# A change to a kernel

A Trainium2 kernel in raw Bass. Each change is traced through the code before it is run; then its result is given, and at the end why.

## The inputs

From the reference program:

~~~python
kernel_name = 'mk_flamingo_gated_d4_seqx_r8_b0d937'
~~~

The reference program's inputs, by name, type and shape:

~~~text
x: float32 [4, 256, 256]
ctx_1024: float32 [4, 256, 128]
g_xattn: float32 [4]
g_ffn: float32 [4]
L0_xattn_in_proj_w: float32 [256, 128]
L0_xattn_conv_w: float32 [256, 4]
L0_xattn_conv_b: float32 [256]
L0_xattn_x_proj_w: float32 [40, 256]
L0_xattn_dt_proj_w: float32 [256, 8]
L0_xattn_dt_proj_b: float32 [256]
L0_xattn_A_log: float32 [256, 16]
L0_xattn_D: float32 [256]
L0_ffn_w_gate: float32 [1024, 256]
L0_ffn_w_up: float32 [1024, 256]
L0_ffn_w_down: float32 [256, 1024]
L1_xattn_Wq: float32 [256, 2048]
L1_xattn_Wk: float32 [128, 2048]
L1_xattn_Wv: float32 [128, 2048]
L1_xattn_Wo: float32 [2048, 256]
L1_xattn_gq: float32 [128]
L1_xattn_gk: float32 [128]
L1_ffn_gate_w: float32 [16, 256]
L1_ffn_expert_gate_up: float32 [16, 352, 256]
L1_ffn_expert_down: float32 [16, 256, 176]
L1_ffn_shared_gate_up: float32 [1408, 256]
L1_ffn_shared_down: float32 [256, 704]
L1_ffn_shared_gate_vec: float32 [1, 256]
L2_xattn_Wq: float32 [128, 128]
L2_xattn_bq: float32 [128]
L2_xattn_Wk: float32 [128, 128]
L2_xattn_bk: float32 [128]
L2_ffn_W1: float32 [1024, 256]
L2_ffn_W2: float32 [256, 1024]
L2_ffn_W3: float32 [1024, 256]
L3_xattn_Wq: float32 [128, 128]
L3_xattn_bq: float32 [128]
L3_xattn_Wk: float32 [128, 128]
L3_xattn_bk: float32 [128]
L3_ffn_gate_weight: float32 [8, 256]
L3_ffn_gate_up_weights: float32 [8, 352, 256]
L3_ffn_down_weights: float32 [8, 256, 176]
L3_ffn_shared_gate_up: float32 [704, 256]
L3_ffn_shared_down: float32 [256, 352]
~~~

## The kernel

This version passes the check below. Parts that the changes do not touch are left out, as marked.

~~~python
def flamingo_kernel(nc, dram, out):
    import concourse.bass as bass
    from concourse import mybir
    from contextlib import ExitStack
    f32, bf16, f32r = mybir.dt.float32, mybir.dt.bfloat16, mybir.dt.float32r
    ALU, ACT = mybir.AluOpType, mybir.ActivationFunctionType
    AX = mybir.AxisListType.X
    P = 128
    DM, TOK, HALF = 256, 1024, 512
    NT, TH = TOK // P, HALF // P
    KC = DM // P
    NS = 16
    HEADS = 16
    HEADS2 = 2 * HEADS
# ... lines 15 to 37 left out
    xn = [place("fixed", f"x_norm{h}", [P, TH, DM]) for h in range(2)]
# ... lines 39 to 55 left out
    epsc = place("fixed", "eps_col", [P, 1])
# ... lines 57 to 64 left out
    scratch = place("fixed", "scratch", [P, 64])
    qs = [place("fixed", f"q_scales{h}", [P, 8 * TH]) for h in range(2)]
    qt = [place("fixed", f"q_tile_scales{i}", [P, 4]) for i in range(2)]
    at["A1"] = at["A2"] = at["fixed"]
    wq = place("A1", "a1_wq", [P, KC, HEADS * P])
    at["WK"] = at["A1"]
    wk = place("A1", "a1_wk", [P, HEADS * P])
    wvo = place("A1", "a1_wvo", [P, HEADS, DM])
# ... lines 73 to 76 left out
    at["B"] = max(at["A1"], at["A2"])
# ... lines 78 to 98 left out
    hst0 = place("Bm", "m_h", [P, 2, HALF])
    hC = [place("Bm", f"m_hC{i}", [P, 2, HALF]) for i in range(2)]
    bcs = [place("Bm", f"m_bc_split{h}", [96, HALF], bf16) for h in range(2)]
    zinv = place("Bm", "m_inv1", [P, 2, HALF])
    hst = [hst0, zinv]
    XW = 96 + 8
    dts = zinv[96:XW, 0, :]
    m_in = place("Bm", "m_in_w", [P, DM])
    m_xw = place("Bm", "m_x_w", [P, 2, XW])
    m_dtw = place("Bm", "m_dtw", [XW, DM])
    zr, zb = ([place("Bm", f"m_z_{n}{h}", [P, TH]) for h in range(2)] for n in ("scale", "bias"))
    xq = [place("Bf", f"q_x{h}", [P, TH, DM], bf16) for h in range(2)]
    xqa = place("Bf", "q_xa", [P, TH, DM])
    xqT = [place("Bf", f"q_xT{h}", [P, KC, HALF], bf16) for h in range(2)]
    sg0 = [place("Bf", f"q_sg{i}", [P, I0]) for i in range(2)]
    h0 = [place("Bf", f"q_h{i}", [P, I0]) for i in range(2)]
    h0a = [place("Bf", f"q_ha{i}", [P, I0]) for i in range(2)]
    hq = place("Bf", "q_hq", [P, I0], bf16)
    hqT = place("Bf", "q_hqT", [P, I0 // P, P], bf16)
    at["W"] = max(at["B1"], at["B3"], at["Bm"], at["Bf"])
    at["W0"] = at["Wd"] = at["W1"] = at["W2"] = at["W4"] = at["W"]
    w0q = [place("W0", f"w0_quant{i}", [P, KC * I0], bf16) for i in range(3)]
    w_values = place("Wd", "w_abs_values", [P, KC * I0])
    wvT = place("W0", "a1_wvT", [P, HEADS // 2, P])
    sel_bc = place("W0", "sel_bc", [96, 2 * NS, P], bf16)
    wo = place("W0", "a1_wo", [P, HEADS // 2, DM])
    du = [du0, place("W0", "m_du1", [P, 2, HALF])]
    Pm = [place("W1", f"a_P{i}", [P, TH, DM]) for i in range(2)]
    PT = place("W1", "a_PT", [P, 2, HALF])
    qh, ql = ([place("W1", f"a_qT_{n}{i}", [P, HALF], f32r) for i in range(2)] for n in ("hi", "lo"))
    kh, kl = (place("W1", f"a_kT_{n}", [P, HALF], f32r) for n in ("hi", "lo"))
    ah, al = (place("W1", f"a_AC_{n}", [P, HALF], f32r) for n in ("hi", "lo"))
    qsq = place("W1", "a_qsq", [P, HALF])
    ksq = qsq
    xTa = [place("W1", f"a_xT_{n}1", [P, KC, HALF], f32r) for n in ("hi", "lo")]
    rk, rks, rqs, nb, mx, rs, ri = (place("W1", f"a_{n}", [P, TH]) for n in
                                    ("rk", "k_sum", "q_sum", "neg_max", "max", "row_sum", "row_inv"))
    rq = [place("W1", f"a_rq{i}", [P, TH]) for i in range(2)]
    rks0, rk0 = (place("W1", f"a_{n}0", [P, 4 * TH]) for n in ("k_sum", "rk"))
    KB = HEADS2 - TH + 1
    ktok = [place("B1a", f"a_k_tok{i}", [P, TH, 4, P]) for i in range(2)]
    voh, vol = ([place("B1a", f"a_wvo_{n}{i}", [P, DM], f32r) for i in range(2)] for n in ("hi", "lo"))
    at["B1a"] = max(at["B1a"], at["Bf"])
    wkh = place("B1a", "a_wk_hi", [P, HEADS * P], f32r)
    wkl = place("WK", "a_wk_lo", [P, HEADS * P], f32r)
    ch, cl = (place("B1a", f"a_ctxT_{n}", [P, TOK], f32r) for n in ("hi", "lo"))
    AQ = KC * P
    awh, awl = ([place(r, f"a_w_{n}{i}", [P, AQ], f32r) for i, r in enumerate(rs_)] for n, rs_ in (("hi", ("B1a", "B1a")), ("lo", ("B1a", "W1"))))
    assert at["B1a"] <= at["B1"]
    sg = [place("W2", f"f_silu{i}", [P, HALF]) for i in range(2)]
    hh, hl = ([place("W2", f"f_h_{n}{i}", [P, HALF], f32r) for i in range(2)] for n in ("hi", "lo"))
    wgh, wgl = ([place("W2", f"f_wgu_{n}{i}", [P, GU], f32r) for i in range(2)] for n in ("hi", "lo"))
    wdh, wdl = ([place("W2", f"f_wd_{n}{i}", [P, DM], f32r) for i in range(3)] for n in ("hi", "lo"))
    wrh, wrl = (place("W2", f"r_w_{n}", [P, KC, 32], f32r) for n in ("hi", "lo"))
    cmb = place("W2", "r_combine", [P, TH, 96], bf16)
    cmbT = [place("W2", f"r_combine_T{i}", [96, HALF], bf16) for i in range(2)]
    xTl1 = place("W2", "x_norm_T1_lo", [P, KC, HALF], f32r)
    rl = place("W2", "r_logits", [P, TH, 24])
    rp = place("W2", "r_probs", [P, TH, 24])
    rr = place("W2", "r_replaced", [P, TH, 24])
    rt = place("W2", "r_top", [P, TH, 8])
    rw = place("W2", "r_weights", [P, TH, 24])
    rc = place("W2", "r_columns", [P, 4, TH])
    aP = place("W2", "am_P", [P, DM])
    am = place("W2", "am_cols", [P, 8])
    at["W3"] = at["W2"]
    aqk = [place("W2", f"am_{n}", [P, HALF]) for n in "qk"]
# ... lines 166 to 171 left out
    ps = stack.enter_context(nc.psum_tensor("psum", [P, 8, 512], f32))
    psb = ps[:, :, :].bitcast(bf16)
    sems = {}
    def S(name):
        if name not in sems:
            sems[name] = stack.enter_context(nc.semaphore(name))
        return sems[name]
# ... lines 179 to 194 left out
    ORDER = ["M", "F0", "A1", "F"]
# ... lines 196 to 214 left out
    gate_col = {"M": 0, "F0": 4, "A1": 1, "F1": 5, "A2": 2, "F2": 6, "A3": 3, "F3": 7}
    ln_index = {s: i + 1 for i, s in enumerate([(b, h) for b in ("M", "F0", "A1", "F1") for h in range(2)])}
    for l in (2, 3):
        for h in range(2):
            ln_index[(f"A{l}", h)] = len(ln_index) + 1
# ... lines 220 to 228 left out
    def put_norm(p, l, h, d=1):
        put(p, "stats", (f"F{l}", h))
        put(p + d, "normalise", (f"F{l}", h))
# ... lines 232 to 237 left out
    def put_attention(p, l, h, d=1):
        put(p - 1, "residual", l - 1, h)
        put(p, "stats", (f"A{l}", h))
        put(p + 2 * d, "normalise", (f"A{l}", h))
# ... lines 242 to 268 left out
    put(2 * FIRST[5] + 3, "residual", 3, 0)
    bank7 = [w for p in sorted(beside) for w in beside[p] if w[0] in ("xT", "logits", "cmbT", "map", "mix", "aT", "apply")]
    VALUE_AT = [2 * v for v in range(HEADS // 2)] + [NS + 6 + v for v in range(HEADS // 2)]
# ... lines 272 to 277 left out
    def _(sp):
        reached = 0
        for name, dst, step, group in LOADS:
            if step > reached:
# ... lines 282 to 285 left out
                elif step == 0.5:
                    sp.wait_ge(S("wvo_copied"), HEADS // 2)
# ... lines 288 to 292 left out
            full = tuple(slice(None) for _ in dst.shape)
# ... lines 294 to 299 left out
    def _(pe):
        mm = nc.tensor.matmul
        def transpose_norm(h, s, banks=(2, 3)):
            pe.wait_ge(S("ln_done"), ln_index[s])
            for c in range(KC):
                for t in range(TH):
                    last = nc.tensor.transpose(ps[:, banks[c], t * P:(t + 1) * P], xn[h][:, t, c * P:(c + 1) * P], ident[:, :])
            last.then_inc(S("xT_psum"), 1)
        def mm3(out, wh, wl, xh, xl, start, stop, **kw):
            mm(out, wh, xh, start=start, stop=False, **kw)
            mm(out, wh, xl, start=False, stop=False, **kw)
            return mm(out, wl, xh, start=False, stop=stop, **kw)
        def ssm(k):
# ... lines 313 to 346 left out
            for g in range(2 * NS + 1):
# ... lines 348 to 359 left out
                if g in VALUE_AT:
                    v = VALUE_AT.index(g)
                    if v == HEADS // 2:
# ... lines 363 to 368 left out
                    mm(ps[:, 4 + v % 2, 0:DM], wvT[:, v % (HEADS // 2), :], wo[:, v % (HEADS // 2), :], start=True, stop=True).then_inc(S("wvo_psum"), 1)
# ... lines 370 to 374 left out
                if g == NS + 2:
                    pe.wait_ge(S("wvo_copied"), HEADS // 2)
                    output(0).then_inc(S("m_out"), 1)
                if g == NS + 15:
                    loaded(pe, "identb")
                    pe.wait_ge(S("wvo_copied"), HEADS - 1)
# ... lines 381 to 389 left out
        def ffn0(k, m_output):
# ... lines 391 to 426 left out
            for t in range(NT + 3):
# ... lines 428 to 432 left out
                if t == 0:
                    pe.wait_ge(S("wvo_copied"), HEADS)
                    pe.wait_ge(S("q_xT"), 1)
                    m_output(1).then_inc(S("m_out"), 1)
                if t == NT + 2:
                    pe.wait_ge(S("q_sg"), 2 * NT)
                    transpose_norm(0, ("A1", 0), (2, 3))
# ... lines 440 to 443 left out
        def attn1(k):
# ... lines 445 to 447 left out
            def keys(i):
                units = range(TH) if i == 0 else (i + TH - 1,)
                for n in units:
                    g, t = n // TH, n % TH
                    sl = slice((g // 4) * HALF + t * P, (g // 4) * HALF + (t + 1) * P)
                    wsl = slice((g % 4) * HALF, (g % 4 + 1) * HALF)
                    if i == 0 and t == 2:
                        pe.wait_ge(S("xT_ready"), 1)
                    last = mm3(ps[:, (4, 5, 2, 3)[t] if i == 0 else 7, :], ch[:, sl], cl[:, sl], wkh[:, wsl], wkl[:, wsl], True, True)
                last.then_inc(S("a_k"), 1)
            def keys_queries(i):
                hi, lo = awh[i % 2], awl[i % 2]
                xh, xl = (xTh, xTl) if i < HEADS else xTa
                if i == 0:
                    keys(0)
                    pe.wait_ge(S("q_h"), 2 * NT)
                elif i < KB:
                    pe.wait_ge(S("a_kT"), i)
                    keys(i)
                pe.wait_ge(S("a_w"), i + 1)
                if i == HEADS:
                    pe.wait_ge(S("xT_ready"), 2)
                if i:
                    pe.wait_ge(S("a_rqs"), i)
                for c in range(KC):
                    last = mm3(ps[:, 6, :], hi[:, c * P:(c + 1) * P], lo[:, c * P:(c + 1) * P], xh[:, c, :], xl[:, c, :],
                               c == 0, c == KC - 1)
                last.then_inc(S("a_q"), 1)
            def norm_transpose(i):
                pe.wait_ge(S("a_qsq"), i + 1)
                pe.wait_ge(S("a_ql"), i + 1)
                for t in range(TH):
                    last = mm(ps[:, 6, t:t + 1], qsq[:, t * P:(t + 1) * P], ones[:, 0:1], start=True, stop=True)
                last.then_inc(S("a_qn"), 1)
                pe.wait_ge(S("a_ktok"), min(i + 1, KB))
                if i >= KB:
                    pe.wait_ge(S("a_kT"), i)
                for t in range(TH):
                    last = nc.tensor.transpose(ps[:, 7, t * P:(t + 1) * P], ktok[i // 4 % 2][:, t, i % 4, :], ident[:, :])
                last.then_inc(S("a_kt"), 1)
            keys_queries(0)
            norm_transpose(0)
# ... lines 490 to 508 stand in the diff
                if i < HEADS2:
                    pe.wait_ge(S("a_kT"), i + 1)
                    pe.wait_ge(S("a_ql"), i + 1)
                    if i:
                        pe.wait_ge(S("a_exp"), i)
                    for t in range(TH):
                        sl = slice(t * P, (t + 1) * P)
                        kv = slice((t // 2) * DM, (t // 2 + 1) * DM)
                        last = mm3(ps[:, 2 + t // 2, (t % 2) * DM:(t % 2 + 1) * DM], qh[i % 2][:, sl], ql[i % 2][:, sl],
                                   kh[:, kv], kl[:, kv], True, True)
                    last.then_inc(S("a_s"), 1)
                if 1 <= i <= HEADS2:
                    pe.wait_ge(S("a_pn"), i)
                    if i > 1:
                        pe.wait_ge(S("a_al"), i - 1)
                    for t in range(TH):
                        b, qb = t // 2, t % 2
                        for kv in range(2):
                            last = nc.tensor.transpose(ps[:, 4 + b, kv * DM + qb * P:kv * DM + (qb + 1) * P],
                                                       Pm[(i - 1) % 2][:, t, kv * P:(kv + 1) * P], ident[:, :])
                    last.then_inc(S("a_pt"), 1)
                if i == HEADS2:
                    pe.wait_ge(S("a_exp"), HEADS2)
# ... lines 532 to 537 stand in the diff
                        for kv in range(2):
                            last = mm(ps[:, 4, b * DM:(b + 1) * DM], ctk[:, ((i - 1) // HEADS) * TH + 2 * b + kv, :],
                                      PT[:, b, kv * DM:(kv + 1) * DM], start=kv == 0, stop=kv == 1)
                    last.then_inc(S("a_ac"), 1)
            pe.wait_ge(S("a_out"), HEADS2)
            nc.tensor.transpose(psb[:, 6, 0:P], identb[:, :], identb[:, :]).then_inc(S("pe_step"), 1)
        def use_bank7(w):
            n = bank7.index(w)
            if n:
                pe.wait_ge(S("b7_free"), n)
        def side(place_):
            for w in beside.get(place_, ()):
                kind = w[0]
                if kind == "xT" or kind == "aT":
                    _, l, h, c = w
                    use_bank7(w)
                    pe.wait_ge(S("ln_done"), ln_index[("F" if kind == "xT" else "A") + str(l), h])
                    for t in range(TH):
                        last = nc.tensor.transpose(ps[:, 7, t * P:(t + 1) * P], xn[1][:, t, c * P:(c + 1) * P], ident[:, :])
                elif kind == "logits":
                    _, l, h = w
                    xh, xl = xTp[h]
                    use_bank7(w)
                    if place_ == -1:
                        pe.wait_ge(S("xT_ready"), 3)
                    pe.wait_ge(S("r_w"), 1 if l == 1 else 2)
                    for t in range(TH):
                        sl = slice(t * P, (t + 1) * P)
                        for c in range(KC):
                            last = mm3(ps[:, 7, t * 32:(t + 1) * 32], xh[:, c, sl], xl[:, c, sl], wrh[:, c, :], wrl[:, c, :],
                                       c == 0, c == KC - 1)
# ... lines 569 to 605 left out
        def ffns(k):
            def gate_up(g):
                l, h, q, j = FT[g]
                xh, xl = xTp[h]
                if g == 0:
                    pe.wait_ge(S("xT_ready"), 3)
# ... lines 612 to 617 left out
                for b in range(2):
                    for c in range(KC):
                        sl = slice((b * KC + c) * P, (b * KC + c + 1) * P)
                        last = mm3(ps[:, 2 + 2 * (g % 2) + b, :], wgh[g % 2][:, sl], wgl[g % 2][:, sl], xh[:, c, :], xl[:, c, :],
# ... lines 622 to 633 left out
            def down(g):
# ... lines 635 to 639 left out
                for t in range(TH):
                    sl = slice(t * P, (t + 1) * P)
                    last = mm3(ps[:, t // 2, (t % 2) * DM:(t % 2 + 1) * DM], hh[g % 2][:, sl], hl[g % 2][:, sl],
                               wdh[g % 3][:, :], wdl[g % 3][:, :], j == 0 and t % 2 == 0, j == NJ[l] - 1, skip_group_check=True)
# ... lines 644 to 657 left out
        for k, s in enumerate(ORDER):
            begin(pe, k)
            if s == "A1":
# ... lines 661 to 668 left out
    def _(act):
        A = nc.scalar.activation
        link = chain(act, "act_chain")
        def copy(out_, in_):
            return A(out_, in_, ACT.Copy)
        def parts(i):
# ... lines 675 to 677 left out
            copy(awh[i % 2][:, :].rearrange("p (c n) -> p c n", c=KC), wq[:, :, (i % HEADS) * P:(i % HEADS + 1) * P]).then_inc(S("a_wh"), 1)
# ... lines 679 to 683 left out
        def ssm(k):
            loaded(act, "small")
            A(tg[:, :], small[:, c_gate:c_gate + 8], ACT.Tanh)
            link(A(negA[:, :, :], small[:, c_al:c_al + 32].rearrange("p (e n) -> p e n", e=2), ACT.Exp))
            link(A(negA[:, :, :], negA[:, :, :], ACT.Copy, scale=-1.0))
            def inputs(h, e):
                act.wait_ge(S("m_conv"), 2 * h + e + 1)
                A(u[h][:, e, :], dlt[h][:, e, :], ACT.Silu, bias=small[:, c_cb + e:c_cb + e + 1]).then_inc(S("m_u"), 1)
# ... lines 692 to 697 left out
            def gate(h):
                act.wait_ge(S("ln_done"), h + 1)
                for t in range(TH):
                    last = A(xn[h][:, t, :], x[:, h * TH + t, :], ACT.Silu, scale=zr[h][:, t:t + 1], bias=zb[h][:, t:t + 1])
                last.then_inc(S("m_z"), 1)
            def magnitude(h):
                y = SOFTPLUS[h][0]
                act.wait_ge(S("m_dpre"), h + 1)
                for e in range(2):
                    b_ = small[:, c_dtb + e:c_dtb + e + 1]
                    A(y[:, e, :], ps[:, 4 * h + e, :], ACT.Abs, bias=b_).then_inc(S("m_abs"), 1)
                    last = A(dlt[h][:, e, :], ps[:, 4 * h + e, :], ACT.Relu, bias=b_)
                last.then_inc(S("m_xs"), 1)
            def exponential(h):
                y = SOFTPLUS[h][0]
                act.wait_ge(S("m_abs"), 2 * h + 2)
                A(y[:, :, :], y[:, :, :], ACT.Exp, scale=-1.0).then_inc(S("m_ex"), 1)
            def sum_weights(i):
                loaded(act, "w0raw")
                return A(w_values[:, :], w0raw[:, i, :], ACT.Abs, accum_out=wabs[:, i:i + 1])
# ... lines 718 to 729 left out
            for h in range(2):
                y, w, lnw = SOFTPLUS[h]
                act.wait_ge(S("m_w"), h + 1)
                A(lnw[:, :, :], w[:, :, :], ACT.Ln).then_inc(S("m_ln"), 1)
            for h in range(2):
# ... lines 735 to 737 left out
                A(y[:, :, :], lnw[:, :, :], ACT.Exp, scale=-1.0).then_inc(S("m_inv"), 1)
# ... lines 739 to 743 left out
            def round_weights(n):
                i, part = n // 4, n // 2 % 2
                piece = w0raw[:, i, part * I0:(part + 1) * I0]
                if n % 2 == 0:
                    act.wait_ge(S("w_scales"), 1)
                    link(A(piece, piece, ACT.Identity, scale=winv[:, i:i + 1], bias=magic[:, :]))
                else:
                    A(piece, piece, ACT.Identity, bias=nmagic[:, :]).then_inc(S("w0_round"), 1)
# ... lines 752 to 755 left out
            for g in range(2 * NS):
# ... lines 757 to 759 left out
                for e in range(2):
                    if g:
                        act.wait_ge(S("m_h"), 2 * (g - 1) + e + 1)
                    A(ps[:, 6 + e, :].rearrange("p (b l) -> p b l", b=2)[:, :, 1:DM],
# ... lines 764 to 781 left out
        def ffn0(k):
            GATE = (3, 2)
            for t in range(NT + 2):
                if t < NT:
# ... lines 786 to 788 left out
                        act.wait_ge(S("q_h"), 2 * (t - 1))
                    for n in range(2):
                        act.wait_ge(S("q_gate"), 2 * t + n + 1)
                        A(sg0[t % 2][:, n * 512:(n + 1) * 512], ps[:, GATE[n], :], ACT.Silu,
                          scale=qs[t // TH][:, t % TH:t % TH + 1]).then_inc(S("q_sg"), 1)
                if t == 3:
                    quantised_inputs(1)
                if t == SPLIT_AT:
                    copy(ch[:, :], ctxT[:, :]).then_inc(S("a_ch"), 1)
                    loaded(act, "wq", "wk")
                    copy(wkh[:, :], wk[:, :]).then_inc(S("a_wkh"), 1)
                if t == NT - 2:
                    parts(0)
                    parts(1)
                if 1 <= t <= NT:
                    i = t - 1
                    act.wait_ge(S("q_inv"), i + 1)
                    if i >= 2:
                        act.wait_ge(S("q_hq"), i - 1)
                    link(A(h0a[i % 2][:, :], h0[i % 2][:, :], ACT.Identity, scale=qt[i % 2][:, 2:3], bias=magic[:, :]))
                    A(h0a[i % 2][:, :], h0a[i % 2][:, :], ACT.Identity, bias=nmagic[:, :]).then_inc(S("q_r"), 1)
                if t >= 2:
                    act.wait_ge(S("q_hTp"), t - 1)
                    if t >= 3:
                        act.wait_ge(S("q_down"), t - 2)
                    copy(hqT[:, :, :].rearrange("p j t -> p (j t)"), psb[:, 5, :]).then_inc(S("q_hT"), 1)
        def attn1(k):
            def value_parts(i):
                if i >= 2:
                    act.wait_ge(S("a_out"), i - 1)
                copy(voh[i % 2][:, :], wvo[:, i % HEADS, :]).then_inc(S("a_voh"), 1)
            def squares(i):
                if i < KB:
                    act.wait_ge(S("a_k"), i + 1)
                if i:
                    act.wait_ge(S("a_qn"), i)
                if i == 0:
                    for b in range(2):
                        last = A(Pm[b][:, :, :], ps[:, 4 - 2 * b:6 - 2 * b, :], ACT.Square)
                    last.then_inc(S("a_ksq"), 1)
# ... lines 829 to 839 stand in the diff
                A(kh[:, :], ps[:, 7, :], ACT.Copy, scale=gqk[:, :]).then_inc(S("a_kh"), 1)
            def ac_hi(i):
                act.wait_ge(S("a_ac"), i + 1)
                if i:
                    act.wait_ge(S("a_out"), i)
                copy(ah[:, :], ps[:, 4, :]).then_inc(S("a_ah"), 1)
            norm_T(1, (2, 3), xTh)
            squares(0)
            keys_hi(0)
            for i in range(HEADS2 + 1):
                if i >= 2:
                    ac_hi(i - 2)
                if i + 1 < HEADS2:
                    squares(i + 1)
                if i + 2 < HEADS2:
                    parts(i + 2)
                if i:
                    value_parts(i - 1)
                if i == 1:
                    norm_T(2, (0, 1), xTa[0])
                if i:
                    act.wait_ge(S("a_pt"), i)
                    if i > 1:
                        act.wait_ge(S("a_ac"), i - 1)
                    copy(PT[:, :, :], ps[:, 4:6, :]).then_inc(S("a_pts"), 1)
                if i + 1 < HEADS2:
                    keys_hi(i + 1)
                if i < HEADS2:
                    act.wait_ge(S("a_nb"), i + 1)
                    if i > 1:
# ... lines 870 to 872 left out
                    for t in range(TH):
                        last = A(Pm[i % 2][:, t, :], ps[:, 2 + t // 2, (t % 2) * DM:(t % 2 + 1) * DM], ACT.Exp,
# ... lines 875 to 878 left out
            copy(scratch[:, 0:8], tg[:, :]).then_inc(S("act_step"), 1)
        def bank7_put(w):
            act.wait_ge(S("b7_put"), bank7.index(w) + 1)
        def side(place_):
            for w in beside.get(place_, ()):
# ... lines 884 to 891 left out
                elif kind == "route":
# ... lines 893 to 895 left out
                    if l == 1:
                        A(rc[:, 3, :], rl[:, :, e], ACT.Exp, scale=-1.0)
                    A(rp[:, :, 0:e], rw[:, :, 0:e], ACT.Exp).then_inc(S("f_ex"), 1)
# ... lines 899 to 901 left out
                elif kind == "map":
                    _, l, s_ = w
                    b, s_ = s_ // 7, s_ % 7
                    if s_ < 2:
                        bank7_put(w)
                        A(aqk[s_][:, :], ps[:, 7, :], ACT.Identity,
                          bias=small[:, c_b + 2 * (l - 2) + s_:c_b + 2 * (l - 2) + s_ + 1]).then_inc(S("b7_free"), 1)
                    elif s_ < 6:
                        act.wait_ge(S("am_nb"), 8 * (l - 2) + 4 * b + s_ - 1)
                        A(aP[:, :], ps[:, 7, 0:DM], ACT.Exp, bias=am[:, 1:2], accum_out=am[:, 2:3]).then_inc(S("am_exp"), 1)
        def ffns(k):
# ... lines 913 to 942 left out
            for g in range(FN + 1):
# ... lines 944 to 946 left out
                if g < FN:
# ... lines 948 to 950 left out
                    A(sg[g % 2][:, :], ps[:, 2 + 2 * (g % 2), :], ACT.Silu).then_inc(S("f_sg"), 1)
# ... lines 952 to 959 left out
        for k, s in enumerate(ORDER):
            begin(act, k)
            if s == "A1":
# ... lines 963 to 970 left out
    def _(dve):
        V = nc.vector
        link = chain(dve, "dve_chain")
        n_tail = [0]
        def stats(h):
            n_tail[0] += 1
            for t in range(TH):
                last = V.bn_stats(bst[:, t, :], x[:, h * TH + t, :])
            link(last)
            for t in range(TH):
                last = V.bn_aggr(mv[:, t, :], bst[:, t, :])
            link(last)
            V.tensor_scalar(ve[:, :], mv[:, :, 1], EPS, None, ALU.add).then_inc(S("ln_var"), 1)
        def normalise(h, dst):
            dve.wait_ge(S("ln_rstd"), n_tail[0])
            for t in range(TH):
                last = V.tensor_scalar(dst[:, t, :], x[:, h * TH + t, :], mv[:, t, 0:1], rstd[:, t:t + 1],
                                       ALU.subtract, ALU.mult)
            last.then_inc(S("ln_done"), 1)
        def tail(h):
            stats(h)
            normalise(h, xn[h])
        def residual(s, h, bank=0):
            xv = x[:, h * TH:(h + 1) * TH, :].rearrange("p t d -> p (t d)")
            c = gate_col[s]
            link(V.scalar_tensor_tensor(xv, ps[:, bank:bank + 2, :].rearrange("p a n -> p (a n)"), tg[:, c:c + 1], xv, ALU.mult, ALU.add))
        def x_lo(n, banks, hi, lo):
# ... lines 998 to 1000 left out
            last.then_inc(S("xT_ready"), 1)
        def quantise_weights():
            dve.wait_ge(S("wabs_sum"), 1)
            link(V.tensor_scalar(wscale[:, :], ps[:, 5, 256:259], 1.0 / (DM * I0), EPS, ALU.mult, ALU.add))
# ... lines 1005 to 1010 left out
        def ssm(k):
            V.memset(ones[:, :], 1.0).then_inc(S("ones_set"), 1)
            V.memset(epsc[:, :], EPS)
# ... lines 1014 to 1018 left out
            def conv(h, e):
# ... lines 1020 to 1023 left out
                for s_ in range(1, 4):
                    last = V.scalar_tensor_tensor(dst[:, :, s_:DM], src[:, :, 0:DM - s_], small[:, c + 3 - s_:c + 4 - s_], dst[:, :, s_:DM],
                                                  ALU.mult, ALU.add)
# ... lines 1027 to 1041 left out
            def plus_one(h):
                y, w, lnw = SOFTPLUS[h]
                dve.wait_ge(S("m_ex"), h + 1)
                V.tensor_scalar(w[:, :, :], y[:, :, :], 1.0, None, ALU.add).then_inc(S("m_w"), 1)
# ... lines 1046 to 1049 left out
            def add_log(h):
# ... lines 1051 to 1053 left out
                link(V.tensor_tensor(dlt[h][:, :, :], dlt[h][:, :, :], lnw[:, :, :], ALU.add))
# ... lines 1055 to 1064 left out
            stats(0)
            conv(1, 0)
            gate_scales(0)
            stats(1)
# ... lines 1069 to 1082 left out
            def gated(h):
                dve.wait_ge(S("m_y"), (h + 1) * NS)
                for e in range(2):
                    last = V.scalar_tensor_tensor(dlt[h][:, e, :], u[h][:, e, :], small[:, c_D + e:c_D + e + 1], ps[:, e, :], ALU.mult, ALU.add)
# ... lines 1087 to 1089 left out
                for e in range(2):
                    last = V.tensor_tensor(u[h][:, e, :].rearrange("p (b l) -> p b l", b=2), dlt[h][:, e, :].rearrange("p (b l) -> p b l", b=2),
                                           xn[h][:, :, :].rearrange("p (b e) l -> p e b l", e=2)[:, e], ALU.mult)
                last.then_inc(S("m_yz"), 1)
            for g in range(2 * NS + 1):
                if g < 2 * NS:
# ... lines 1096 to 1098 left out
                    for e in range(2):
                        dve.wait_ge(S("m_dA"), 2 * g + e + 1)
                        V.tensor_tensor_scan(hst[g % 2][:, e, :], ps[:, 6 + e, :], dBu[g % 2][:, e, :], 0.0, ALU.mult, ALU.add).then_inc(S("m_h"), 1)
# ... lines 1102 to 1112 left out
                if g == NS + 4:
                    dve.wait_ge(S("m_out"), 1)
                    residual("M", 0, 4)
                    V.tensor_copy(scratch[:, 12:13], epsc[:, :]).then_inc(S("m_res"), 1)
                if g == NS + 5:
                    stats(0)
                if g == NS + 8:
                    normalise(0, xn[0])
# ... lines 1121 to 1128 left out
        def quantise_x(h):
                q = qs[h]
                am_, s_, r_, su = q[:, 4:8], q[:, 8:12], q[:, 12:16], q[:, 16:20]
                link(V.tensor_reduce(am_, xn[h][:, :, :], AX, ALU.max, apply_absolute_value=True))
                link(V.tensor_scalar(s_, am_, 1.0 / 127.0, EPS, ALU.mult, ALU.add))
# ... lines 1134 to 1136 left out
                for t in range(TH):
                    last = V.tensor_scalar(xqa[:, t, :], xn[h][:, t, :], q[:, 12 + t:13 + t], MAGIC, ALU.mult, ALU.add)
# ... lines 1139 to 1142 left out
        def ffn0(k):
            UP = (6, 7)
            def output(t):
                dve.wait_ge(S("q_down"), t + 1)
                V.scalar_tensor_tensor(x[:, t, :], ps[:, t % 2, 0:DM], qs[t // TH][:, 20 + t % TH:21 + t % TH], x[:, t, :],
                                       ALU.mult, ALU.add).then_inc(S("q_out"), 1)
# ... lines 1149 to 1153 left out
            for t in range(NT):
# ... lines 1155 to 1157 left out
                for n in range(2):
                    sl = slice(n * 512, (n + 1) * 512)
                    dve.wait_ge(S("q_up"), 2 * t + n + 1)
                    dve.wait_ge(S("q_sg"), 2 * t + n + 1)
                    V.scalar_tensor_tensor(h0[t % 2][:, sl], ps[:, UP[n], :], q[:, 16 + t % TH:17 + t % TH],
                                           sg0[t % 2][:, sl], ALU.mult, ALU.mult).then_inc(S("q_h"), 1)
                dve.wait_ge(S("q_h"), 2 * t + 2)
                link(V.tensor_reduce(r[:, 0:1], h0[t % 2][:, :], AX, ALU.max, apply_absolute_value=True))
                link(V.tensor_scalar(r[:, 1:2], r[:, 0:1], 1.0 / 127.0, EPS, ALU.mult, ALU.add))
                V.reciprocal(r[:, 2:3], r[:, 1:2]).then_inc(S("q_inv"), 1)
                link(V.tensor_scalar(q[:, 20 + t % TH:21 + t % TH], r[:, 1:2], wscale[:, 2:3], tg[:, gate_col["F0"]:gate_col["F0"] + 1], ALU.mult, ALU.mult))
                if t == 0:
                    dve.wait_ge(S("m_out"), 2)
                    residual("M", 1, 4)
                    V.tensor_copy(scratch[:, 12:13], epsc[:, :]).then_inc(S("m_res"), 1)
                    dve.wait_ge(S("m_res"), 2)
                    stats(1)
                    quantise(2)
                if t == 1:
                    normalise(1, xn[1])
                    dve.wait_ge(S("ln_done"), ln_index[("F0", 1)])
                    quantise_x(1)
                if t:
                    within_8_bits(t - 1)
                if t >= 3:
                    output(t - 3)
                if t == NT - 2:
                    dve.wait_ge(S("q_out"), TH)
                    stats(0)
                if t == NT - 1:
                    normalise(0, xn[0])
            within_8_bits(NT - 1)
            output(NT - 3)
            output(NT - 2)
        def attn1(k):
            x_lo(1, (2, 3), xTh, xTl)
            t = NT - 1
            dve.wait_ge(S("q_down"), t + 1)
            V.scalar_tensor_tensor(x[:, t, :], ps[:, t % 2, 0:DM], qs[t // TH][:, 20 + t % TH:21 + t % TH], x[:, t, :],
                                   ALU.mult, ALU.add).then_inc(S("q_out"), 1)
            dve.wait_ge(S("q_out"), NT)
            stats(1)
            def key_norms(i):
                dve.wait_ge(S("a_ksq"), i + 1)
                if i:
                    dve.wait_ge(S("a_rk"), i)
                if i == 0:
                    for b in range(2):
                        last = V.tensor_reduce(rks0[:, 8 * b:8 * b + 8], Pm[b][:, :, :].rearrange("p t (c d) -> p (t c) d", c=2), AX, ALU.add)
                    last.then_inc(S("a_rks"), 1)
                else:
                    V.tensor_reduce(rks[:, :], ksq[:, :].rearrange("p (n d) -> p n d", n=4), AX, ALU.add).then_inc(S("a_rks"), 1)
            def queries_lo(i):
                dve.wait_ge(S("a_qh"), i + 1)
                V.tensor_tensor(ql[i % 2][:, :], ps[:, 6, :], qh[i % 2][:, :].bitcast(f32), ALU.subtract).then_inc(S("a_ql"), 1)
            def keys_scaled(i):
                dve.wait_ge(S("a_rk"), i + 1)
                if i == 0:
                    for b in range(2):
                        last = V.tensor_tensor(ktok[0][:, 2 * b:2 * b + 2, :, :].rearrange("p t n d -> p (t n) d"),
                                               ps[:, 4 - 2 * b:6 - 2 * b, :].rearrange("p t (n d) -> p (t n) d", n=4),
                                               bc(rk0[:, 8 * b:8 * b + 8].unsqueeze(2), [P, 8, P]), ALU.mult)
                    last.then_inc(S("a_ktok"), 1)
                else:
                    g, t = (i + TH - 1) // TH, (i + TH - 1) % TH
                    if g >= 2:
                        dve.wait_ge(S("a_kt"), 4 * (g - 1))
                    V.tensor_tensor(ktok[g % 2][:, t, :, :], ps[:, 7, :].rearrange("p (n d) -> p n d", n=4),
                                    bc(rk[:, :].unsqueeze(2), [P, 4, P]), ALU.mult).then_inc(S("a_ktok"), 1)
            def query_norms(i):
                dve.wait_ge(S("a_qn"), i + 1)
                if i:
                    dve.wait_ge(S("a_rq"), i)
                V.tensor_copy(rqs[:, :], ps[:, 6, 0:TH]).then_inc(S("a_rqs"), 1)
            def keys_lo(i):
                dve.wait_ge(S("a_kh"), i + 1)
                V.scalar_tensor_tensor(kl[:, :], ps[:, 7, :], gqk[:, :], kh[:, :].bitcast(f32), ALU.mult, ALU.subtract).then_inc(S("a_kT"), 1)
            def ac_lo(i):
                dve.wait_ge(S("a_ah"), i + 1)
                V.tensor_tensor(al[:, :], ps[:, 4, :], ah[:, :].bitcast(f32), ALU.subtract).then_inc(S("a_al"), 1)
            key_norms(0)
            queries_lo(0)
            keys_scaled(0)
            query_norms(0)
            keys_lo(0)
            normalise(1, xn[1])
            for i in range(HEADS2):
                if i >= 2:
                    ac_lo(i - 2)
                if i + 1 < KB:
                    key_norms(i + 1)
                if i + 1 < HEADS2:
                    queries_lo(i + 1)
                if i + 1 < KB:
                    keys_scaled(i + 1)
                if i == 1:
                    x_lo(2, (0, 1), xTa[0], xTa[1])
                dve.wait_ge(S("a_s"), i + 1)
                link(V.tensor_reduce(mx[:, :], ps[:, 2:4, :].rearrange("p a (b n) -> p (a b) n", b=2), AX, ALU.max))
                dve.wait_ge(S("a_rq"), i + 1)
                if i:
                    dve.wait_ge(S("a_exp"), i)
                V.scalar_tensor_tensor(nb[:, :], mx[:, :], -1.0, rq[i % 2][:, :], ALU.mult, ALU.mult).then_inc(S("a_nb"), 1)
# ... lines 1261 to 1278 stand in the diff
            dve.wait_ge(S("pe_step"), 1)
            residual("A1", 1)
            V.tensor_copy(scratch[:, 8:9], epsc[:, :]).then_inc(S("dve_step"), 1)
        def take_logits(l, h):
            e = E1 if l == 1 else E3
            nl = e + 1 if l == 1 else e
            V.tensor_copy(rl[:, :, 0:nl], ps[:, 7, 0:TH * 32].rearrange("p (t n) -> p t n", t=TH)[:, :, 0:nl]).then_inc(S("b7_free"), 1)
            dve.wait_ge(S("b7_free"), bank7.index(("logits", l, h)) + 1)
            V.memset(rp[:, :, e:24], -1.0)
            link(V.tensor_reduce(rc[:, 0, :], rl[:, :, 0:e], AX, ALU.max))
            V.tensor_tensor(rw[:, :, 0:e], rl[:, :, 0:e], bc(rc[:, 0, :].unsqueeze(2), [P, TH, e]), ALU.subtract).then_inc(S("f_shift"), 1)
        def router(l, h):
            e, top = (E1, TOP1) if l == 1 else (E3, TOP3)
            n = e + 1
            dve.wait_ge(S("f_ex"), (0 if l == 1 else 2) + h + 1)
            link(V.tensor_reduce(rc[:, 1, :], rp[:, :, 0:e], AX, ALU.add))
            link(V.reciprocal(rc[:, 1, :], rc[:, 1, :]))
            link(V.tensor_tensor(rp[:, :, 0:e], rp[:, :, 0:e], bc(rc[:, 1, :].unsqueeze(2), [P, TH, e]), ALU.mult))
            for t in range(TH):
                last = V.max(rt[:, t, :], rp[:, t, 0:e])
            link(last)
            link(V.memset(rt[:, :, top:8], -1.0))
            for t in range(TH):
                last = V.match_replace(rr[:, t, :], rt[:, t, :], rp[:, t, :], 0.0)
            link(last)
            link(V.tensor_tensor(rw[:, :, 0:e], rp[:, :, 0:e], rr[:, :, 0:e], ALU.subtract))
            if l == 1:
                link(V.tensor_reduce(rc[:, 2, :], rw[:, :, 0:e], AX, ALU.add))
                link(V.reciprocal(rc[:, 2, :], rc[:, 2, :]))
                link(V.tensor_tensor(rw[:, :, 0:e], rw[:, :, 0:e], bc(rc[:, 2, :].unsqueeze(2), [P, TH, e]), ALU.mult))
                link(V.tensor_scalar(rc[:, 3, :], rc[:, 3, :], 1.0, None, ALU.add))
# ... lines 1310 to 1319 left out
        def side(place_):
            for w in beside.get(place_, ()):
                kind = w[0]
                if kind == "residual":
                    _, l, h = w
                    dve.wait_ge(S("f_down"), FIRST[2 * (l - 1) + h + 1])
                    residual(f"F{l}", h)
                    V.tensor_copy(scratch[:, 12:13], epsc[:, :]).then_inc(S("x_added"), 1)
                elif kind == "stats":
                    stats(w[1][1])
                elif kind == "normalise":
                    normalise(w[1][1], xn[1])
# ... lines 1332 to 1337 left out
                elif kind == "apply":
# ... lines 1339 to 1341 left out
                    c = gate_col[f"A{l}"]
                    V.scalar_tensor_tensor(xv, ps[:, 7, :], tg[:, c:c + 1], xv, ALU.mult, ALU.add).then_inc(S("b7_free"), 1)
# ... lines 1344 to 1352 left out
                elif kind == "map" and w[2] % 7 >= 2:
# ... lines 1354 to 1357 left out
                    if s_ < 6:
                        V.tensor_reduce(am[:, 0:1], ps[:, 7, 0:DM], AX, ALU.max).then_inc(S("am_max"), 1)
# ... lines 1360 to 1368 left out
                elif kind == "map_norm":
# ... lines 1370 to 1375 left out
                    V.tensor_copy(scratch[:, 13:14], epsc[:, :]).then_inc(S("b7_free"), 1)
                elif kind == "mix":
# ... lines 1378 to 1380 left out
                    V.tensor_tensor(f2w[:, j, GU:WJ], wmix[:, 0, :], wmix[:, 1, :], ALU.add)
                    V.tensor_tensor(f2w[:, j + 1, GU:WJ], wmix[:, 0, :], wmix[:, 1, :], ALU.subtract).then_inc(S("b7_free"), 1)
                    dve.wait_ge(S("b7_free"), bank7.index(w) + 1)
                elif kind == "butterfly":
                    st = w[1]
                    for b in range(0, NJ[2], 2 * st):
                        lo_, hi_ = f2w[:, b:b + st, GU:WJ], f2w[:, b + st:b + 2 * st, GU:WJ]
                        link(V.tensor_tensor(wmix[:, 0:st, :], lo_, hi_, ALU.subtract))
                        link(V.tensor_tensor(lo_, lo_, hi_, ALU.add))
# ... lines 1390 to 1394 left out
        def ffns(k):
# ... lines 1396 to 1400 left out
            for g in range(FN + 1):
# ... lines 1402 to 1416 left out
                for q, h in ((5, 0),):
                    if 2 * g + 1 == 2 * FIRST[q] + 3:
                        V.tensor_copy(scratch[:, 10 + h:11 + h], epsc[:, :]).then_inc(S("x_final"), 1)
            dve.wait_ge(S("f_down"), FN)
            residual("F3", 1)
            V.tensor_copy(scratch[:, 11:12], epsc[:, :]).then_inc(S("x_final"), 1)
        for k, s in enumerate(ORDER):
            begin(dve, k)
            if s == "A1":
# ... lines 1426 to 1433 left out
    def _(pool):
# ... lines 1435 to 1440 left out
        def parts(i):
            pool.wait_ge(S("a_wh"), i + 1)
            G.tensor_tensor(awl[i % 2][:, :].rearrange("p (c n) -> p c n", c=KC), wq[:, :, (i % HEADS) * P:(i % HEADS + 1) * P],
# ... lines 1444 to 1450 left out
        def value_parts(i):
            pool.wait_ge(S("a_voh"), i + 1)
            G.tensor_tensor(vol[i % 2][:, :], wvo[:, i % HEADS, :], voh[i % 2][:, :].bitcast(f32), ALU.subtract).then_inc(S("a_vol"), 1)
        def norms(i):
            pool.wait_ge(S("a_rks"), i + 1)
            if i:
                pool.wait_ge(S("a_ktok"), i)
            r, s_ = (rk0, rks0) if i == 0 else (rk, rks)
            G.tensor_scalar(r[:, :], s_[:, :], 1.0 / P, EPS, ALU.mult, ALU.add).then_inc(S("a_rk_var"), 1)
            pool.wait_ge(S("a_rk_var"), i + 1)
            G.tensor_tensor(r[:, :], r[:, :], mhalf[:, :] if i else bc(mhalf[:, 0:1], [P, 4 * TH]), ALU.pow).then_inc(S("a_rk"), 1)
        def norm_q(i):
# ... lines 1463 to 1465 left out
            G.tensor_scalar(rq[i % 2][:, :], rqs[:, :], 1.0 / P, EPS, ALU.mult, ALU.add).then_inc(S("a_rq_var"), 1)
# ... lines 1467 to 1479 left out
        def side(place_):
            for w in beside.get(place_, ()):
                if w[0] == "stats":
                    rstd_of()
                elif w[0] == "router_w":
                    router_lo(3)
        pool.wait_ge(S("mhalf_set"), 1)
        rstd_of()
        rstd_of()
        for k, s in enumerate(ORDER):
            if s == "F0":
                rstd_of()
                context_lo()
                key_weights_lo()
                parts(0)
                parts(1)
                rstd_of()
                continue
            if s == "A1":
                begin(pool, k)
                rstd_of()
                norms(0)
                norm_q(0)
                for i in range(HEADS2 + 1):
                    if i + 1 < KB:
                        norms(i + 1)
                    if i + 2 < HEADS2:
                        parts(i + 2)
                    if i:
                        value_parts(i - 1)
                    if i + 1 < HEADS2:
                        norm_q(i + 1)
# ... lines 1512 to 1518 stand in the diff
                continue
            if s == "F":
                begin(pool, k)
                router_lo(1)
                gu_lo(0)
                gu_lo(1)
                d_lo(0)
                for g in range(FN):
                    side(2 * g)
                    if g + 2 < FN:
                        gu_lo(g + 2)
                    if g + 1 < FN:
                        d_lo(g + 1)
                    side(2 * g + 1)
                continue
            if s == "M":
                begin(pool, k)
                for g in range(2 * NS):
                    pool.wait_ge(S("m_Bcopy"), g + 1)
                    pool.wait_ge(S("m_du"), 2 if g else 1)
                    if g >= 2:
                        pool.wait_ge(S("m_h"), 2 * (g - 1))
                    G.tensor_tensor(dBu[g % 2][:, :, :], du[g // NS][:, :, :], bc(Bs[g % 3][:, :].unsqueeze(1), [P, 2, HALF]),
                                    ALU.mult).then_inc(S("m_dBu"), 1)
                    if g == NS + 7:
                        rstd_of()
    stack.close()
def kernel(**inputs):
    import numpy as np
    import ml_dtypes
# ... lines 1549 to 1552 left out
    P = 128
# ... lines 1554 to 1632 left out
~~~

## The check

Each version is built for the chip and then run in the instruction-level simulator with its race detector on. The run must end, and the outputs must be finite and agree with the reference within bounds. A version can fail by a data race, a semaphore race, a deadlock, NaN or inf, wrong values, a read of memory that it has not written, or a refusal by the build. The simulator fills memory that was never written with NaN and refuses most reads of bytes that still belong to an earlier tile.

## Change 1, to the kernel above

~~~diff
--- before.py
+++ after.py
@@ -490,19 +490,6 @@
             for i in range(HEADS2 + 2):
                 if i + 1 < HEADS2:
                     keys_queries(i + 1)
-                if i == 2:
-                    pe.wait_ge(S("xT_ready"), 2)
-                if i >= 2:
-                    pe.wait_ge(S("a_al"), i - 1)
-                    pe.wait_ge(S("a_vol"), i - 1)
-                    if i == HEADS + 2:
-                        pe.wait_ge(S("a_res"), 1)
-                    for t in range(TH):
-                        sl = slice(t * P, (t + 1) * P)
-                        last = mm3(ps[:, t // 2, (t % 2) * DM:(t % 2 + 1) * DM], ah[:, sl], al[:, sl],
-                                   voh[i % 2][:, :], vol[i % 2][:, :],
-                                   (i - 2) % HEADS == 0 and t % 2 == 0, (i - 2) % HEADS == HEADS - 1, skip_group_check=True)
-                    last.then_inc(S("a_out"), 1)
                 if i == 0:
                     pe.wait_ge(S("q_out"), NT)
                     transpose_norm(1, ("A1", 1), (0, 1))
@@ -532,6 +519,19 @@
                     transpose_norm(0, ("F1", 0), (2, 3))
                 if i + 1 < HEADS2:
                     norm_transpose(i + 1)
+                if i == 2:
+                    pe.wait_ge(S("xT_ready"), 2)
+                if i >= 2:
+                    pe.wait_ge(S("a_al"), i - 1)
+                    pe.wait_ge(S("a_vol"), i - 1)
+                    if i == HEADS + 2:
+                        pe.wait_ge(S("a_res"), 1)
+                    for t in range(TH):
+                        sl = slice(t * P, (t + 1) * P)
+                        last = mm3(ps[:, t // 2, (t % 2) * DM:(t % 2 + 1) * DM], ah[:, sl], al[:, sl],
+                                   voh[i % 2][:, :], vol[i % 2][:, :],
+                                   (i - 2) % HEADS == 0 and t % 2 == 0, (i - 2) % HEADS == HEADS - 1, skip_group_check=True)
+                    last.then_inc(S("a_out"), 1)
                 if 1 <= i <= HEADS2:
                     pe.wait_ge(S("a_pts"), i)
                     for b in range(2):
@@ -829,11 +829,11 @@
                 elif i < KB:
                     A(ksq[:, :], ps[:, 7, :], ACT.Square).then_inc(S("a_ksq"), 1)
                 act.wait_ge(S("a_q"), i + 1)
-                act.wait_ge(S("a_rks"), min(i + 1, KB))
-                A(qsq[:, :], ps[:, 6, :], ACT.Square).then_inc(S("a_qsq"), 1)
                 if i > 1:
                     act.wait_ge(S("a_s"), i - 1)
                 copy(qh[i % 2][:, :], ps[:, 6, :]).then_inc(S("a_qh"), 1)
+                act.wait_ge(S("a_rks"), min(i + 1, KB))
+                A(qsq[:, :], ps[:, 6, :], ACT.Square).then_inc(S("a_qsq"), 1)
             def keys_hi(i):
                 act.wait_ge(S("a_kt"), i + 1)
                 act.wait_ge(S("gqk_ready"), 1)
@@ -1261,18 +1261,18 @@
                 if i + 1 < HEADS2:
                     query_norms(i + 1)
                     keys_lo(i + 1)
+                if i == HEADS + 2:
+                    dve.wait_ge(S("a_out"), HEADS)
+                    residual("A1", 0)
+                    V.tensor_copy(scratch[:, 12:13], epsc[:, :]).then_inc(S("a_res"), 1)
+                if i == HEADS + 3:
+                    stats(0)
+                if i == HEADS + 4:
+                    normalise(0, xn[0])
                 dve.wait_ge(S("a_exp"), i + 1)
                 if i:
                     dve.wait_ge(S("a_pn"), i)
                 V.reciprocal(ri[:, :], rs[:, :]).then_inc(S("a_ri"), 1)
-                if i == HEADS + 1:
-                    dve.wait_ge(S("a_out"), HEADS)
-                    residual("A1", 0)
-                    V.tensor_copy(scratch[:, 12:13], epsc[:, :]).then_inc(S("a_res"), 1)
-                if i == HEADS + 2:
-                    stats(0)
-                if i == HEADS + 3:
-                    normalise(0, xn[0])
             ac_lo(HEADS2 - 2)
             x_lo(3, (2, 3), xTh, xTl)
             ac_lo(HEADS2 - 1)
@@ -1512,7 +1512,7 @@
                     if i < HEADS2:
                         pool.wait_ge(S("a_ri"), i + 1)
                         G.tensor_tensor(Pm[i % 2][:, :, :], Pm[i % 2][:, :, :], bc(ri[:, :].unsqueeze(2), [P, TH, DM]), ALU.mult).then_inc(S("a_pn"), 1)
-                    if i == HEADS + 2:
+                    if i == HEADS + 3:
                         rstd_of()
                 pool.wait_ge(S("a_pn"), HEADS2)
                 G.tensor_copy(scratch[:, 16:17], mhalf[:, 0:1]).then_inc(S("pool_step"), 1)
~~~

### Trace

1. The hunks in order.
   - PE: the output block (banks 0-1; `ah`, `al`, `voh`, `vol`; `a_out`) moves below `norm_transpose(i + 1)`, taking its waits `xT_ready`, `a_al`, `a_vol` and `a_res` along.
   - ACT `squares`: the copy to `qh` with `a_qh` moves ahead of the `a_rks` wait and the Square into `qsq`. Both read bank 6.
   - DVE: the A1 half-0 residual, stats and normalise move one trip later (18, 19, 20) and ahead of the `a_exp` wait.
   - Pool: `rstd_of()` moves from trip 18 to trip 19.

2. PE move, first trips: can it close a cycle? At i=2 the output waits `a_al` ≥ 1, from `ac_lo(0)` at the start of DVE trip 2, and `xT_ready` ≥ 2, from `x_lo(2, ...)` in DVE trip 1. It then raises `a_out` to 1. ACT needs that 1 in `ac_hi(1)` and `value_parts(2)`, both in trip 3. `norm_transpose(3)`, now ahead of the output, needs `a_qsq`, `a_ql` and `a_ktok` for unit 3, made in ACT and DVE trip 2 without `a_out` ≥ 1. No cycle.

3. Middle trip 18: the output waits `a_res` ≥ 1, and the residual now follows `keys_lo(19)`, which needs `a_kh` ≥ 20. `keys_hi(19)` needs `a_kt` ≥ 20, raised by `norm_transpose(19)`, which now precedes the output on PE. ACT trip 18 needs `a_out` ≥ 16, supplied by PE trip 17. DVE's own `a_out` ≥ 16 is that same increment. The start=True write of unit 16 into banks 0-1 still follows the residual's read. This place closes.

4. Last trips: at i=32 the output needs `a_al` ≥ 31, already required by that trip's transposes. At i=33 it needs `a_al` = 32 from the final `ac_lo(31)`. The ACT lines after its exponential are left out, so `ac_hi(31)` and `norm_T(3)` there are not traced. Slots: `voh[i % 2]` holds unit i-2 and is rewritten only after `a_out` ≥ i-1. AC's write to bank 4 stays behind the `a_al` wait in the transpose block.

5. LayerNorm move: stats in DVE trip 19 precede `a_ri` = 20. Pool multiplies P for trip 19 after that and then runs `rstd_of()`. Normalise in DVE trip 20 waits `ln_rstd`, reachable without pool trip 20. The reader `transpose_norm(0, ("F1", 0), (2, 3))` runs at PE trip 32 behind `ln_done`. It is ordered.

6. ACT swap, buffers: `ksq = qsq`, so the Square must not overwrite the key squares before DVE has reduced them. `act.wait_ge(S("a_rks"), min(i + 1, KB))` still sits directly ahead of the Square, and `a_qn` ≥ i guards PE's earlier read. `qh` keeps its `a_s` ≥ i-1 wait. Both close.

7. ACT swap, bank 6: is DVE's read still behind both ACT reads? `queries_lo(i)` waits `a_qh` ≥ i+1 and reads `ps[:, 6, :]`. Before the change, the copy that raised `a_qh` came after the Square on a strict FIFO engine, so both ACT reads preceded DVE's. Now `a_qh` fires first, and `A(qsq[:, :], ps[:, 6, :], ACT.Square)` still has to read the bank.

8. Does another wait separate them? The Square waits `a_rks` ≥ i+1, which DVE raises in `key_norms(i)` immediately before `queries_lo(i)`; it does not wait for `a_ql`. DVE does not wait for `a_qsq`. For i=5, `a_rks` = 6 and `a_qh` = 6 leave both readers free together, over 512 columns and all 128 partitions. At i ≥ 29 the `a_rks` wait is already met at 29, so the Square starts directly behind the copy. PE's later write to bank 6 waits for both `a_qsq` and `a_ql`, so only the two reads collide.

9. Does read against read count? The Trainium skill's PSUM page says ScalarE and VectorE on one bank and quadrant at once raise PSUM_COLLISION, reads against reads included, and that readers mostly receive wrong data. The printed attention code orders other shared reads, among them: `a_kh` before `keys_lo`, `a_ah` before `ac_lo`, `a_nb` before the exponential.

10. Weighing: the PE, DVE and Pool moves close on printed waits. The one unordered pair is the Square against `queries_lo` on bank 6, and it recurs from unit 0 to unit 31. The data are only read, so values would stay right in a model without collisions; the doubt is whether the detector reports read pairs. The forecast is a PSUM bank conflict, met at unit 0.

Verdict before the run: it fails with a data race (chance of passing: 36 in 100).

### Result

The version failed with a data race.

~~~text
PsumBankConflict: PSUM bank conflict (core 0): Activation READ(psum) and the earlier DVE READ(psum) both use PSUM bank 6, partitions 0-31, and nothing orders them: the earlier instruction is DVE instruction #318 and engine Activation is only synchronized with DVE instructions through #317.
Prior Instruction I-9704 : DVE TensorTensor wait:S[a_qh]>=1 out=[dt.float32r@a_qT_lo0_152_set:[[512, 128], [1, 512]]] in=[dt.float32@psum_set+3072:[[4096, 128], [1, 512]], dt.float32@a_qT_hi0_150_set:[[512, 128], [1, 512]]] op=AluOpType.subtract  update:S[a_ql]++1
Current Instruction I-6961 : ACT Activation wait:S[a_rks]>=1 out=[dt.float32@a_qsq_158_set:[[512, 128], [1, 512]]] in=[dt.float32@psum_set+3072:[[4096, 128], [1, 512]], 0, 1, 0] func=ActivationFunctionType.Square  update:S[a_qsq]++1
~~~

## Trying a fix

Steps 7 and 8 found this fault: DVE #318, `queries_lo(0)` behind `a_qh` ≥ 1, and the ACT Square behind `a_rks` ≥ 1 both read bank 6. DVE #317 is `key_norms(0)`, which raises `a_rks`. The Square must also wait for `a_ql`, leaving the early `a_qh` in place.

~~~diff
--- before.py
+++ after.py
@@ -834,4 +834,5 @@
                 copy(qh[i % 2][:, :], ps[:, 6, :]).then_inc(S("a_qh"), 1)
                 act.wait_ge(S("a_rks"), min(i + 1, KB))
+                act.wait_ge(S("a_ql"), i + 1)
                 A(qsq[:, :], ps[:, 6, :], ACT.Square).then_inc(S("a_qsq"), 1)
             def keys_hi(i):
~~~

`a_ql` ≥ i+1 completes DVE's read before the Square, for all 32 units. The risk is a cycle, but `queries_lo(i)` needs only `a_qh` from the same ACT call, already raised, and DVE's trip i-1 start needs ACT's exponential of trip i-2. From unit 29 on the wait newly binds and still closes. The moved output and LayerNorm blocks could show a fault the first one hid, especially near the left-out tail. Chance of passing: 88 in 100.

The patched version passed the check.

The run confirms the patch and, with it, the moved blocks on PE, DVE and Pool; nothing was run on a chip. It cures the fault: the Square waits for `queries_lo`, and the early `a_qh` stays. Given up is an overlap of the two readers. "From unit 29 on the wait newly binds" is false: the wait adds order from unit 0. "Needs only `a_qh`" leaves out `key_norms(i)` and `ac_lo(i-3)`, which stand earlier in the same DVE trip, i-1. They close too: `a_ksq` and `a_ah` for them are raised earlier on ACT than the new wait.

## Why change 1 failed

The rule that decides the case is on the Trainium skill's PSUM page: ScalarE and VectorE on one bank and quadrant at once collide, reads against reads included, and colliding readers mostly get wrong data. The message names such a pair of reads on bank 6 that nothing orders. Before the change, strict FIFO order on ACT put the Square ahead of the copy whose increment releases DVE. A chip would be harmed if the two reads overlap; not run.

The trace in hindsight. The forecast of the trace was right. Steps 7 and 8 decided it, and they hold: `KB` is 29, so the `a_rks` wait asks for no more than 29. Step 4 said that ACT lines after its exponential were left out; the finding does not rest on them. The first result settles step 10's doubt: the detector does report a pair of reads, and at unit 0. It does not settle the moved PE, DVE and Pool blocks by itself. The patched version leaves those blocks as change 1 put them and passed, so the check found no second fault in them.

To carry over. When accesses of ScalarE or VectorE to one PSUM bank and quadrant are reordered, check which of them raises the semaphore that releases the other engine's access there. An access that now comes after that increment needs some other order against the other engine's access, such as a wait for it, even if both only read.
